# A change to a kernel

A Trainium2 kernel in raw Bass. Each change is traced through the code before it is run; then its result is given, and at the end why.

## The kernel

This version passes the check below. Parts that the changes do not touch are left out, as marked.

~~~python
from contextlib import ExitStack
import concourse.bass as bass
from concourse import mybir
F32 = mybir.dt.float32
I32 = mybir.dt.int32
I16 = mybir.dt.int16
BF16 = mybir.dt.bfloat16
F32R = mybir.dt.float32r
ALU = mybir.AluOpType
ACT = mybir.ActivationFunctionType
X = mybir.AxisListType.X
N, D = 6250, 16
EDGES, E = 200000, 200704
NP, NJ, JT = 6272, 56, 49
CH, T = 128, 1568
# ... lines 16 to 18 left out
TB0, NB0 = 8, 196
# ... lines 20 to 25 left out
NG, HG = 24, 8
# ... lines 27 to 45 left out
    def at(self, n):
        return self.sem, n + self.base
# ... lines 48 to 56 left out
    def on(self, d):
        return Blk(self.i, self.k + d, self.n, self.tb, self.u)
    def count(self, per, more):
        return self.i * (self.u * per) + (self.k * per + more)
# ... lines 61 to 64 left out
def due(count):
    return not isinstance(count, int) or count > 0
# ... lines 67 to 87 left out
def program(nc, io, out):
    ctx = ExitStack()
    with ctx:
# ... lines 91 to 99 left out
        def dram(name, shape, dt=F32):
            return nc.dram_tensor(name, shape, dt, kind="Internal").ap()
        V, S, PE, PO, SP = nc.vector, nc.scalar, nc.tensor, nc.gpsimd, nc.sync
        table8 = dram("node_table8", (NP, 8 * D))
        table9 = dram("node_table9", (NP, 9 * D))
        sums = dram("running_sums", (E + 8, D))
# ... lines 106 to 122 left out
        before = sb("chain_mask", [CH, CH])
# ... lines 124 to 146 left out
        PS = ctx.enter_context(nc.psum_tensor("PS", [128, 8, 512], F32))
# ... lines 148 to 176 left out
        dst_c = io["dst"].rearrange("(p t) -> p t", p=CH)
        ea8_c = io["edge_attr_8"].rearrange("(p t) f -> p t f", p=CH)
        src_c = io["src"].rearrange("(p t) -> p t", p=CH)
        dst_blocks = io["dst"].rearrange("(b t) -> b t", t=32)
# ... lines 181 to 189 left out
        def setup_sync():
# ... lines 191 to 196 left out
            SP.dma_start(xn[:, 0:48, :], io["x"][0:6144, :].rearrange("(j p) f -> p j f", p=128)).then_inc(*x_in.up(16))
            SP.dma_start(xn[0:N - 6144, 48, :], io["x"][6144:N, :]).then_inc(*x_in.up(16))
# ... lines 199 to 367 left out
        idx = [sb(f"idx{k}", [CH, TB0], I32, L) for k in range(U0)]
        flb = [sb(f"flb{k}", [CH, TB0, 3], F32, L) for k in range(U0)]
        h = [sb(f"h{k}", [CH, TB0, D], F32, L) for k in range(U0)]
        efT = [sb(f"efT{k}", [128, 2, CH], F32, L) for k in range(U0)]
        M = [sb(f"M{k}", [CH, TB0, C2], F32, L) for k in TWO]
        ST = [sb(f"ST{k}", [CH, 2, TB0, C2], F32, L) for k in range(U0)]
        minus = sb("minus_ident", [128, 128], F32, L)
        e2 = sb("e2", [CH, TB0, C2], F32, L)
        PX = [sb(f"PX{k}", [CH, 2, TB0, C2], F32, L) for k in range(U0)]
        wa = PS[0:CH, 0:2, :].rearrange("p b (t c) -> p (b t) c", c=C2)
        wm = PS[0:CH, 2:4, :].rearrange("p b (t c) -> p (b t) c", c=C2)
        below = PS[0:CH, 4:8, :].rearrange("p b (t c) -> p (b t) c", c=C2)
        cf = [sb(f"cf{k}", [CH, C2], F32, L) for k in TWO]
        SEARCH_PER, SEARCH_TAIL, SEARCH_VECTOR_TAIL = 2, 16, 8
        SEARCH_2 = U0 * (SEARCH_TAIL - SEARCH_VECTOR_TAIL) + 2
        found = ExitStack()
        g2 = sb("lasts_got", [128, JT, LASTS], I32, found)
        g3 = g2[:, :, :].rearrange("p j c -> p (j c)")[:, 0:JT * 32].rearrange("p (j c) -> p j c", c=32)
        def search_pool(js):
            if js[0] == 0:
                PO.wait_ge(*full_up.next())
                PO.nop(nofuse=True)
            for j in js:
                PO.indirect_dma_start(g2[:, j, :], None, io["dst_lasts"],
                                      bass.IndirectOffsetOnAxis(ap=at_i[0][:, j:j + 1], axis=0)).then_inc(*lasts_in.up(16))
        def search_pool_2(js):
            if js[0] == 0:
                PO.wait_ge(*block_up.next())
                PO.nop(nofuse=True)
            for j in js:
                PO.indirect_dma_start(g3[:, j, :], None, dst_blocks,
                                      bass.IndirectOffsetOnAxis(ap=at_i[1][:, j:j + 1], axis=0)).then_inc(*block_in.up(16))
        def search_vector():
            at_most = g2[:, :, :].bitcast(F32)
            V.wait_ge(*lasts_in.next(16 * JT))
            V.tensor_tensor(at_most, g2[:, :, :], bc(nid[:, :], LASTS, 2), ALU.is_le).then_inc(*vd.up())
            V.wait_ge(*vd.now())
            V.tensor_reduce(at_f[:, :], at_most, X, ALU.add).then_inc(*vd.up())
            V.wait_ge(*vd.now())
            V.scalar_tensor_tensor(out=at_f[:, :], in0=full[:, :], scalar=float(LASTS), in1=at_f[:, :],
                                   op0=ALU.mult, op1=ALU.add).then_inc(*vd.up())
            V.wait_ge(*vd.now())
            V.tensor_scalar(at_f[:, :], at_f[:, :], float(E // 32 - 1), None, ALU.min).then_inc(*vd.up())
            V.wait_ge(*vd.now())
            V.tensor_copy(at_i[1][:, :], at_f[:, :]).then_inc(*block_up.up())
        def count_in_blocks():
            at_most = g3.bitcast(F32)
            V.wait_ge(*block_in.next(16 * JT))
            V.tensor_tensor(at_most, g3, bc(nid[:, :], 32, 2), ALU.is_le).then_inc(*vd.up())
            V.wait_ge(*vd.now())
            V.tensor_reduce(has[:, :], at_most, X, ALU.add).then_inc(*vd.up())
            V.wait_ge(*vd.now())
            V.scalar_tensor_tensor(out=upto[:, 1:], in0=at_f[:, :], scalar=32.0, in1=has[:, :],
                                   op0=ALU.mult, op1=ALU.add).then_inc(*v2t.up())
        def search_vector_2():
            V.wait_ge(*t2v.next())
            V.tensor_tensor(has[:, :], upto[:, 1:], PS[:, 0, 0:JT], ALU.is_gt).then_inc(*vd.up())
            V.tensor_scalar(at_f[:, :], upto[:, 1:], -1.0 - E, None, ALU.add).then_inc(*vd.up())
            V.tensor_scalar(begin_f[:, :], PS[:, 0, 0:JT], -float(SKIP), None, ALU.add).then_inc(*vd.up())
            V.tensor_copy(first_idx[:, :], first_of[:, :]).then_inc(*vd.up())
            V.wait_ge(*vd.now())
            V.tensor_tensor(at_f[:, :], at_f[:, :], has[:, :], ALU.mult).then_inc(*vd.up())
            V.tensor_tensor(begin_f[:, :], begin_f[:, :], has[:, :], ALU.mult).then_inc(*vd.up())
            V.wait_ge(*vd.now())
            V.tensor_scalar(begin_idx[:, :], begin_f[:, :], float(SKIP), None, ALU.add).then_inc(*vd.up())
            V.tensor_scalar(end_idx[:, 0:JT], at_f[:, :], float(E), None, ALU.add).then_inc(*vd.up())
            V.wait_ge(*vd.now())
        def search_tensor():
            PE.wait_ge(*v2t.next())
            PE.matmul(PS[:, 0, 0:JT], down[0][:, :], upto[:, 1:], start=True, stop=False)
            PE.matmul(PS[:, 0, 0:JT], down[1][:, :], upto[:, 0:JT], start=False, stop=True).then_inc(*t2v.up())
        l_clear, w_in = signal("l0_cleared"), signal("l0_weights")
        l_ix = four("l_ix")
        l_in, l_fl, l_g, l_st, l_ms = four("l_in"), four("l_fl"), four("l_g"), four("l_st"), four("l_ms")
        l_wa, l_wm, l_e2, l_fw, l_bw, l_a = sem("l_wa"), sem("l_wm"), sem("l_e2"), sem("l_fw"), sem("l_bw"), sem("l_a")
# ... lines 443 to 450 stand in the diff
        m_rows_c = m_rows.rearrange("(p t) c -> p t c", p=CH)
        def l0_first_vector():
            V.tensor_scalar(minus[:, :], ident[:, :], -1.0, None, ALU.mult).then_inc(*l_clear.up())
            V.memset(waug[:, :], 0.0).then_inc(*l_clear.up())
            V.memset(M[1][:, TB0 - 1, :], 0.0).then_inc(*l_clear.up())
            V.memset(ST[U0 - 1][:, :, TB0 - 1, :], 0.0).then_inc(*l_clear.up())
            V.wait_ge(*l_clear.now())
        def l0_first_sync():
            SP.wait_ge(*l_clear.next(4))
            for q in range(4):
                for o, w, b in ((0, "L0_gnn_W_attn", "L0_gnn_b_attn"), (C2, "L0_gnn_W_msg", "L0_gnn_b_msg")):
                    SP.dma_start(waug[32 * q:32 * q + D, o:o + C2], io[w]).then_inc(*w_in.up(16))
                    SP.dma_start(waug[32 * q + D:32 * q + D + 1, o:o + C2], io[b].rearrange("(a n) -> a n", a=1))\
                        .then_inc(*w_in.up(16))
            SP.wait_ge(*w_in.now())
        def l0_sync():
            def load_sources(b):
                if due(n := b.slot(16 * TB0, 0)):
                    SP.wait_ge(l_g[b.k], n)
                    SP.nop(nofuse=True)
                SP.dma_start(idx[b.k][:, :], src_c[:, b.cols()]).then_inc(l_ix[b.k], 16)
            def load_in(b):
                if due(n := b.on(-U0).count(2, 2)):
                    SP.wait_ge(l_wm, n)
                    SP.nop(nofuse=True)
                SP.dma_start(efT[b.k][:, :, :], io["edge_attr_16_t"][:, bass.ds(b.i * (2 * U0) + 2 * b.k, 2), :])\
                    .then_inc(l_in[b.k], 16)
            def load_fl(b):
                if due(n := b.on(-U0).count(TB0, TB0)):
                    SP.wait_ge(l_s, n)
                    SP.nop(nofuse=True)
                SP.dma_start(flb[b.k][:, :, :], flags[:, b.cols(), :]).then_inc(l_fl[b.k], 16)
            def store_sums(b):
                SP.wait_ge(l_s, b.count(TB0, TB0))
                SP.nop(nofuse=True)
                for c in TWO:
                    SP.dma_start(s_rows_c[c][:, b.cols(), :], ST[b.k][:, c, :, :]).then_inc(l_st[b.k], 16)
            def store_maxima(b):
                SP.wait_ge(l_bw, b.count(TB0 - 1, TB0 - 1))
                SP.nop(nofuse=True)
                SP.dma_start(m_rows_c[:, b.cols(), :], M[b.k % 2][:, :, :]).then_inc(l_ms[b.k], 16)
            def first(b):
                for k in range(3):
                    load_sources(b.on(k))
                load_in(b)
                load_fl(b)
                load_in(b.on(1))
            def body(b):
                if b.on(3).exists():
                    load_sources(b.on(3))
                if b.on(2).exists():
                    load_in(b.on(2))
                if b.on(1).exists():
                    load_fl(b.on(1))
                if b.on(-1).exists():
                    store_maxima(b.on(-1))
                if b.on(-2).exists():
                    store_sums(b.on(-2))
            def last(b):
                store_maxima(b)
                store_sums(b.on(-1))
                store_sums(b)
            loop(SP, body, NB0, TB0, first=first, last=last, u=U0)
            for k in range(U0):
                SP.wait_ge(l_st[k], 32 * NB0 // U0)
                SP.wait_ge(l_ms[k], 16 * NB0 // U0)
        def l0_pool():
            def gather(b):
                PO.wait_ge(l_ix[b.k], b.slot(16, 16))
                if due(n := b.on(-U0).count(1, 1)):
                    PO.wait_ge(l_t, n)
                    PO.nop(nofuse=True)
# ... lines 523 to 529 stand in the diff
                    n = U0 * b.i + b.k - (NB0 - U0 * SEARCH_TAIL)
                    if n < SEARCH_2 and SEARCH_PER * n < JT:
                        search_pool(range(SEARCH_PER * n, min(SEARCH_PER * n + SEARCH_PER, JT)))
                    m = n - SEARCH_2
                    if m >= 0 and SEARCH_PER * m < JT:
                        search_pool_2(range(SEARCH_PER * m, min(SEARCH_PER * m + SEARCH_PER, JT)))
            loop(PO, gather, NB0, TB0, u=U0, tail=SEARCH_TAIL)
# ... lines 537 to 581 stand in the diff
                for n in (3, 2, 1, 0):
                    less_maxima(b, n)
                search_tensor()
                weigh(b.on(-1), 1, 1)
                weigh(b, 0, 1)
                weigh(b, 1, 1)
            loop(PE, body, NB0, TB0, first=first, last=last, u=U0)
        def l0_scalar():
            def exp_half(b, half):
                S.wait_ge(l_le, b.count(2, 2 - half))
                if due(n := b.on(-U0).count(TB0, TB0)):
                    S.wait_ge(l_s, n)
# ... lines 594 to 604 stand in the diff
                act.then_inc(l_x, 1)
            loop(S, body, NB0, TB0, u=U0)
# ... lines 607 to 615 stand in the diff
            def forward(b, q):
# ... lines 617 to 630 stand in the diff
                if due(k := b.count(TB0 - 1, n)):
                    V.wait_ge(l_bw, k)
                V.scalar_tensor_tensor(out=m[:, q, :], in0=m[:, q + 1, :], scalar=flb[b.k][:, q, 2:3],
                                       in1=m[:, q, :], op0=ALU.add, op1=ALU.max).then_inc(l_bw, 1)
            def factor(b):
                V.wait_ge(l_bw, b.count(TB0 - 1, TB0 - 1))
                if due(n := b.on(-2).count(1, 1)):
                    V.wait_ge(l_q, n)
                V.scalar_tensor_tensor(out=cf[b.k % 2][:, :], in0=M[1 - b.k % 2][:, TB0 - 1, :],
                                       scalar=flb[b.k][:, 0, 0:1], in1=M[b.k % 2][:, 0, :],
                                       op0=ALU.add, op1=ALU.subtract).then_inc(l_a, 1)
            def exp_by_source(b):
                P = PX[b.k]
                V.wait_ge(l_ex, b.count(3, 3))
                if due(n := b.on(-U0).count(TB0, TB0)):
                    V.wait_ge(l_s, n)
                V.tensor_tensor(P[:, 1, 0:OWN, :].rearrange("p t (i o) -> p t i o", i=D),
                                P[:, 0, 0:OWN, :].rearrange("p t (i o) -> p t i o", i=D),
                                bc(h[b.k][:, 0:OWN, :], D, 3), ALU.mult).then_inc(l_t, 1)
            def carried(b):
                if due(n := b.slot(32, 0)):
                    V.wait_ge(l_st[b.k], n)
                V.wait_ge(l_ex, b.count(3, 3))
                if due(n := b.count(TB0, 0)):
# ... lines 655 to 678 stand in the diff
                if a:
                    backward(a, 0)
                if c:
# ... lines 682 to 688 stand in the diff
                    exp_by_source(c)
                if a:
                    backward(a, 3)
                if c:
# ... lines 693 to 717 stand in the diff
                    count_in_blocks()
            def last(b):
                backward(b, 0)
                carried(b.on(-1))
                backward(b, 1)
                exp_by_source(b.on(-1))
                for n in range(2, TB0 - 1):
                    backward(b, n)
                factor(b)
                for c in (b.on(-1), b):
# ... lines 728 to 739 stand in the diff
        l0_first_sync()
        nc.all_engine_barrier()
        l0_sync()
        l0_pool()
        l0_tensor()
        l0_scalar()
        l0_vector()
        nc.all_engine_barrier()
        found.close()
        end = TB0 - 1
        last_m, last_s = M[1][:, end, :], ST[U0 - 1][:, :, end, :]
        mT = [sb(f"mT{k}", [128, 3, CH + 1], F32, L) for k in TWO]
        w1 = sb("w1", [128, CH], F32, L)
        w2 = sb("w2", [128, CH], F32, L)
        rsc = sb("rsc", [128, CH], F32, L)
        inT = sb("inT", [128, 3, CH], F32, L)
        px = PX[0][:, :, :, :].rearrange("p a t c -> p (a t c)")
        carry, got, mt = px[:, 0:3 * C2], px[:, 3 * C2:6 * C2], px[:, 6 * C2:7 * C2]
        ea = px[:, 7 * C2:9 * C2].rearrange("p (a c) -> p a c", a=2)
        q_got, q_new, q_put = signal("rows_got"), signal("rows_merged"), signal("rows_put")
        def two_of(ap):
            return ap.rearrange("p (a c) -> p a c", a=2)
        def chain_tensor():
            for k in TWO:
                for c in range(3):
                    of = last_s[:, c - 1, 128 * k:128 * k + 128] if c else last_m[:, 128 * k:128 * k + 128]
                    PE.transpose(PS[:, c, 0:CH], of, ident[0:CH, 0:CH]).then_inc(*t2v.up())
                PE.wait_ge(*v2t.next(3))
                for c in range(3):
                    PE.transpose(PS[0:CH, 4 + c, 0:128], mT[k][:, c, 0:CH], ident[:, :]).then_inc(*t2v.up())
        def chain_scalar():
            for k in TWO:
                S.wait_ge(*v2s.next(2))
                S.activation(w1[:, :], w1[:, :], ACT.Exp).then_inc(*s2v.up())
                S.activation(w2[:, :], w2[:, :], ACT.Exp).then_inc(*s2v.up())
            S.wait_ge(*v2s.next(2))
            S.activation(ea[:, :, :], ea[:, :, :], ACT.Exp).then_inc(*s2v.up())
        def chain_pool():
            PO.indirect_dma_start(got[:, 0:C2], None, m_rows,
                                  bass.IndirectOffsetOnAxis(ap=patch_sum_src[:, 0:1], axis=0)).then_inc(*q_got.up(16))
            for c in TWO:
                PO.indirect_dma_start(got[:, C2 + c * C2:2 * C2 + c * C2], None, s_rows[c],
                                      bass.IndirectOffsetOnAxis(ap=patch_sum_src[:, 0:1], axis=0)).then_inc(*q_got.up(16))
            PO.wait_ge(*q_new.next())
            PO.nop(nofuse=True)
            for c in TWO:
                PO.indirect_dma_start(s_rows[c], bass.IndirectOffsetOnAxis(ap=patch_sum[:, 0:1], axis=0),
                                      got[:, C2 + c * C2:2 * C2 + c * C2], None, bounds_check=lim_s, oob_is_err=False)\
                    .then_inc(*q_put.up(16))
            PO.wait_ge(*q_put.now())
        def chain_vector():
            V.tensor_scalar(rsc[:, :], cc_row[:, :], BIG, -BIG, ALU.mult, ALU.add).then_inc(*vd.up())
            for k in TWO:
                V.memset(mT[k][:, :, :], 0.0).then_inc(*vd.up())
            for k in TWO:
                V.wait_ge(*t2v.next(3))
                V.wait_ge(*vd.now())
                V.tensor_copy(inT[:, :, :], PS[:, 0:3, 0:CH]).then_inc(*v2t.up())
                V.wait_ge(*v2t.now())
                V.tensor_tensor_scan(mT[k][:, 0, 1:], rsc[:, :], inT[:, 0, :], 0.0, ALU.add, ALU.max).then_inc(*vd.up())
# ... lines 800 to 835 left out
        def rows_pool():
            for k in range(7):
                for j in range(7):
                    for c in TWO:
                        PO.indirect_dma_start(rb[k][:, j, c * C2:c * C2 + C2], None, s_rows[c],
                                              bass.IndirectOffsetOnAxis(ap=end_idx[:, 7 * k + j:7 * k + j + 1], axis=0))\
                            .then_inc(r_in[k], 16)
        def rows_vector():
            for k in range(7):
                js = slice(7 * k, 7 * k + 7)
# ... lines 846 to 905 left out
        def times_tensor(more=False):
            PE.wait_ge(*bd_up.next())
            PE.wait_ge(*xT_up.next())
            for k in range(7):
                mm = PE.matmul(PS[:, 2 + k // 4, 128 * (k % 4):128 * (k % 4) + 128],
                               xT[:, 128 * k:128 * k + 128], blockdiag[:, :, :].rearrange("p g o -> p (g o)"), start=(not more or k % 4 == 0), stop=not more)
            mm.then_inc(*prod_up.up())
        def carried_tensor():
            for g in range(NPG):
                PE.wait_ge(*node_up.next())
                for j in range(4 * g, min(4 * g + 4, JT)):
                    mm = PE.matmul(prod_ps[:, D * j:D * j + D], node_of[g % 3][:, 128 * (j % 4):128 * (j % 4) + 128], carried[:, :],
                                   start=False, stop=(j in (31, JT - 1)))
                mm.then_inc(*node_used.up())
# ... lines 920 to 955 left out
        more = sb("more", [CH, 2, 8], F32, L)
# ... lines 957 to 966 left out
        def coef_sync():
            SP.dma_start(tyi[:, :], io["edge_type_8"].rearrange("(p t) -> p t", p=CH)).then_inc(*ty_in.up(16))
# ... lines 969 to 993 left out
        def coef_vector():
# ... lines 995 to 1013 left out
            for k, (row, of) in enumerate(((fr, last_of), (fr, first_of), (lr, last_of), (lr, first_of))):
                V.tensor_scalar(q_[k][:, :], row[:, :], of[:, 0:1], None, ALU.is_equal).then_inc(*vd.up())
# ... lines 1016 to 1156 left out
        def expand_tensor(R, x, wide):
# ... lines 1158 to 1160 left out
            for k in range(7):
# ... lines 1162 to 1164 left out
                for q in range(4):
                    mm = PE.matmul(PS[:, at + q, 0:2 * R * D], xT[:, 128 * k:128 * k + 128],
                                   wide[:, 2 * q:2 * q + 2, :].rearrange("p s n -> p (s n)"))
                mm.then_inc(*tab_ps.up())
# ... lines 1169 to 1195 left out
        def conv(no, name, edge, weights, always=None):
            L, early, expanding = ExitStack(), ExitStack(), ExitStack()
            both = always is not None
            R = 9 if both else 8
# ... lines 1200 to 1205 left out
            yr, yg, run, turned, kp, hot_ = [], [], [], [], [], []
# ... lines 1207 to 1217 left out
            def buffers():
                for k in TWO:
# ... lines 1220 to 1223 left out
                    turned.append(sb(f"{name}turned{k}", [CH, TBC, D], F32, L))
# ... lines 1225 to 1228 left out
            LAG = 2 if both else 1
# ... lines 1230 to 1240 left out
            def rows(b, half, from_):
                return from_[some(b, NG + 16 * half, 16), :].rearrange("(a t) c -> a (t c)", a=1).to_broadcast([128, 2048])
            def load_low(b, half):
                if not make:
                    return
                if due(n := b.on(-1).count(4 * KT, 2 * KT * half + 2 * KT)):
                    SP.wait_ge(*h_oh.at(n))
                    SP.nop(nofuse=True)
                SP.dma_start(rb2[half][:, :], rows(b, half, pick_b)).then_inc(h_rb[half].sem, 16)
            def load_high(b, half):
                if due(n := groups(b.on(-1), 4 * half + 4)):
                    SP.wait_ge(*h_mk.at(n))
                    SP.nop(nofuse=True)
                for h in TWO:
                    of = pick_a[h, some(b, NG + 16 * half, 16), :].rearrange("(a t) c -> a (t c)", a=1)
                    SP.dma_start(ra[half][64 * h:64 * h + 64, :], of.to_broadcast([64, 2048])).then_inc(h_ra[half].sem, 16)
# ... lines 1257 to 1269 left out
            def conv_sync():
                def store_sums(b):
                    SP.wait_ge(*c_tp.at(b.count(1, 1)))
                    SP.nop(nofuse=True)
                    SP.dma_start(sums_c[:, b.cols(), :], turned[b.k][:, :, :]).then_inc(c_st[b.k].sem, 16)
                def first(b):
                    for half in TWO:
                        load_low(b.on(1), half)
                        load_high(b.on(1), half)
# ... lines 1279 to 1293 left out
            def conv_pool():
                def gather(b):
# ... lines 1296 to 1300 left out
                    for q in range(NG):
# ... lines 1302 to 1307 left out
                        PO.indirect_dma_start(to, None, table, bass.IndirectOffsetOnAxis(ap=ix[b.k][:, q:q + 1], axis=0))\
                            .then_inc(c_g[b.k].sem, 16)
                loop(PO, gather, **LOOP)
            def conv_tensor():
                def pick_rows(b, q, m0, m1):
# ... lines 1313 to 1316 left out
                    for m in range(m0, m1):
# ... lines 1318 to 1321 left out
                        mm = PE.matmul(PS[:, 4 + q % 2, :], parts[:, n % 2, n // 2, :],
                                       hot_[q % 2][:, n // 2, :], start=(m == 0), stop=(m == PICKS - 1))
                    if m0 < m1 == PICKS:
                        mm.then_inc(h_g.sem, 1)
                def weigh_rows(b, q):
# ... lines 1327 to 1329 left out
                    for r in range(4):
                        mm = PE.matmul(weighed(q)[:, r, 0:R * D], mx[q % (1 + LAG)][:, 128 * r:128 * r + 128],
                                       every[:, 0:R, :].rearrange("p r o -> p (r o)"))
                    mm.then_inc(h_sel.sem, 1)
# ... lines 1334 to 1364 left out
            def conv_scalar():
# ... lines 1366 to 1384 left out
                def turn(b):
# ... lines 1386 to 1388 left out
                    S.activation(turned[b.k][:, :, :], run[b.k][:, :, :].rearrange("p f t -> p t f"), ACT.Copy)\
# ... lines 1390 to 1416 left out
            def conv_vector():
# ... lines 1418 to 1444 left out
                def scale_picked(b, q):
# ... lines 1446 to 1450 left out
                    ts = slice(NG - Y0 + 4 * q, NG - Y0 + 4 * q + 4)
                    V.tensor_tensor(yg[b.k][:, ts, 0:8 * D].rearrange("p t (r o) -> p t r o", r=8),
                                    weighed(q)[:, :, 0:8 * D].rearrange("p t (r o) -> p t r o", r=8),
                                    bc(co[b.k][:, ts, :], D, 3), ALU.mult).then_inc(c_pr.sem, 1)
                def scale_gathered(b, n):
                    ts = slice(4 * n, 4 * n + 4)
# ... lines 1457 to 1459 left out
                    prods = yg[b.k][:, ts, 0:8 * D].rearrange("p t (r o) -> p t r o", r=8)
                    V.tensor_tensor(prods, prods, bc(co[b.k][:, ts, :], D, 3), ALU.mult).then_inc(c_sc.sem, 1)
                def halve(b, ts, width):
                    y = yg[b.k]
                    V.tensor_tensor(y[:, ts, 0:width], y[:, ts, 0:width], y[:, ts, width:2 * width], ALU.add)\
                        .then_inc(c_tr.sem, 1)
                def by_feature(b, ts):
                    return run[b.k][:, :, ts].rearrange("p f t -> p t f")
# ... lines 1468 to 1472 left out
                def add_both(b, k):
# ... lines 1474 to 1476 left out
                    elif k in (6, 7, 8, 9, 14, 15, 16):
# ... lines 1478 to 1482 left out
                        halve(b, slice(8 * n, 8 * n + 8), 4 * D)
                    elif k in (10, 11, 17, 18):
                        n = k - 10 if k < 12 else k - 15
                        V.wait_ge(*c_tr.at(b.count(NTR, (2, 4, 9, 10)[n])))
                        halve(b, slice(14 * n, 14 * n + 14), 2 * D)
                    elif k in (12, 19):
                        n = (k - 12) // 7
                        V.wait_ge(*c_tr.at(b.count(NTR, 6 + 6 * n)))
                        halve(b, slice(28 * n, 28 * n + 28), D)
                    elif k in (13, 20):
# ... lines 1493 to 1499 left out
                        ts = slice(28 * n, 28 * n + 28)
                        V.tensor_tensor(by_feature(b, ts), y[:, ts, 0:D], y[:, ts, 8 * D:], ALU.add).then_inc(c_msg.sem, 1)
# ... lines 1502 to 1505 left out
                def add_typed(b, k):
                    y = yg[b.k]
                    if k == 0:
                        V.wait_ge(*c_g[b.k].at(b.slot(16 * NG, 16 * NG)))
                        run_free(b)
                        V.tensor_tensor(by_feature(b, slice(0, NG)), yr[b.k][:, :, :], bc(norm[:, some(b, 0, NG)], D, 2),
                                        ALU.mult).then_inc(c_msg.sem, 1)
                    elif k < 5:
                        V.wait_ge(*c_pr.at(groups(b, 2 * k)))
                        halve(b, slice(8 * k - 8, 8 * k), 4 * D)
                    elif k < 7:
                        n = k - 5
                        V.wait_ge(*c_tr.at(b.count(NTR, 2 + 2 * n)))
                        halve(b, slice(16 * n, 16 * n + 16), 2 * D)
                    elif k == 7:
                        V.wait_ge(*c_tr.at(b.count(NTR, 6)))
                        V.tensor_tensor(by_feature(b, slice(NG, TBC)), y[:, :, 0:D], y[:, :, D:2 * D], ALU.add)\
# ... lines 1523 to 1587 left out
            def ends_pool():
                for j in range(JT):
                    PO.indirect_dma_start(agg[:, j, :], None, sums,
                                          bass.IndirectOffsetOnAxis(ap=end_idx[:, j:j + 1], axis=0)).then_inc(s_agg, 16)
            def prepare():
# ... lines 1593 to 1596 left out
                for half in TWO:
                    load_low(b, half)
                    load_high(b, half)
# ... lines 1600 to 1651 left out
        def begin_pool():
            PO.wait_ge(*x_done.now())
            PO.nop(nofuse=True)
            for j in range(JT):
                PO.indirect_dma_start(x_first, bass.IndirectOffsetOnAxis(ap=begin_idx[:, j:j + 1], axis=0), xn[:, j, :], None,
# ... lines 1657 to 1659 left out
            PO.indirect_dma_start(chunk_x[:, :], None, x_rows, bass.IndirectOffsetOnAxis(ap=first_idx[:, 0:1], axis=0))\
                .then_inc(*x_put.up(16))
            PO.wait_ge(*x_put.now())
        def conv_by_source(wide):
            L = ExitStack()
            G, HT, HX = TB // 4, TB // 2, TB // 4
            GX = HX * D
# ... lines 1667 to 1693 left out
            dst_cols = io["dst"].rearrange("(p t) -> p t", p=CH)
# ... lines 1695 to 1742 left out
            def m_pool():
                def gather(b):
# ... lines 1745 to 1748 left out
                    for q in range(HT):
                        PO.indirect_dma_start(yg[b.k][:, q, :], None, table8,
                                              bass.IndirectOffsetOnAxis(ap=ix[b.k][:, q:q + 1], axis=0)).then_inc(m_g[b.k], 16)
                loop(PO, gather, NB, TB)
            def m_tensor():
                def turn_x(b):
# ... lines 1755 to 1757 left out
                    for h in TWO:
                        mm = PE.transpose(x_ps[:, 128 * h:128 * h + 128],
                                          xs[:, HX * h:HX * h + HX, :].rearrange("p t f -> p (t f)"), ident[:, :])
                    mm.then_inc(c_turn, 1)
                def rows_of(b, h):
# ... lines 1763 to 1766 left out
                    for t0, t1 in ((0, 4), (4, HX)):
                        mm = PE.matmul(y_ps(h)[:, t0 * 128:t1 * 128], xt[0:GX, h, :],
                                       wide[0:GX, t0:t1, :].rearrange("p t n -> p (t n)"))
                    mm.then_inc(c_y, 1)
                def spread(b, q):
                    PE.wait_ge(c_lhs, b.count(G, q + 1))
                    for two in TWO:
                        j = 2 * q + two
                        PE.wait_ge(c_wd, b.count(2 * G, j + 1))
                        for r in TWO:
                            for part in TWO:
                                for k in TWO:
                                    mm = PE.matmul(PS[:, 6 + k, 0:A7 // 2], lhs[(G * b.k + q) % 2][:, 2 * two + r, part, :],
                                                   hr[(2 * G * b.k + j) % 4][:, r, k * A7 // 2:(k + 1) * A7 // 2],
                                                   start=False, stop=False)
                        mm.then_inc(c_ag, 1)
# ... lines 1783 to 1855 left out
            def m_vector():
# ... lines 1857 to 1860 left out
                def carry_on(b):
# ... lines 1862 to 1871 left out
                    row = xr[b.k][:, :, :].rearrange("p f t -> p (f t)")
                    V.tensor_tensor_scan(row, kx[b.k][:, :, :].rearrange("p f t -> p (f t)"), row, 0.0, ALU.mult, ALU.add)\
                        .then_inc(c_fill, 1)
                def weigh(b, h):
                    if h == 0:
                        V.wait_ge(m_co[b.k], b.slot(16, 16))
                    if h < 2:
                        V.wait_ge(c_y, b.count(2, h + 1))
                        ts = slice(HT + HX * h, HT + HX * h + HX)
                        rows = y_ps(h).rearrange("p (t r o) -> p t r o", t=HX, r=8)
                    else:
                        V.wait_ge(m_g[b.k], b.slot(16 * HT, 16 * HT))
                        ts = slice(0, HT)
                        rows = yg[b.k][:, ts, :].rearrange("p t (r o) -> p t r o", r=8)
                    V.tensor_tensor(yg[b.k][:, ts, :].rearrange("p t (r o) -> p t r o", r=8), rows,
                                    bc(co[b.k][:, ts, :], D, 3), ALU.mult).then_inc(c_pr, 1)
# ... lines 1888 to 1914 left out
                def by_group(b, q):
# ... lines 1916 to 1920 left out
                    ts = slice(4 * q, 4 * q + 4)
                    V.tensor_tensor(lhs[(G * b.k + q) % 2][:, :, :, :].rearrange("p t r (a f) -> p (t r) a f", a=8),
                                    bc(mhl[b.k][:, ts, :, :].rearrange("p t r f -> p (t r) f"), 8, 2),
                                    bc(mkb[b.k][:, ts, :].rearrange("p t (r a) -> p (t r) a", r=2), D, 3), ALU.mult).then_inc(c_lhs, 1)
                def first(b):
                    carry_on(b)
                def body(b):
                    pv = b.on(-1) if b.on(-1).exists() else None
                    for q in range(G):
# ... lines 1930 to 1934 left out
                        if q in (0, 1, 2):
                            weigh(b, q)
# ... lines 1937 to 2012 left out
        def log_softmax_scalar():
            S.wait_ge(*soft_up.next())
            S.activation(tn[:, :, :], hn[:, :, :], ACT.Exp).then_inc(*exp_up.up())
# ... lines 2016 to 2018 left out
        typed_convs = [conv(n, f"r{n}", coefs, io["L1_gnn_" + W].rearrange("r i o -> i r o")) for n, W in enumerate(("W1", "W2"))]
        for n, (root, bias) in enumerate((("root1", "b1"), ("root2", "b2"))):
# ... lines 2021 to 2035 left out
            times_sync(io["L1_gnn_" + root])
            row_sync(io["L1_gnn_" + bias])
# ... lines 2038 to 2052 left out
        wide2 = expand_nodes("e2", xn, io["L2_gnn_W_msg_tp"], hold)
# ... lines 2054 to 2059 left out
        def update_sync():
            SP.dma_start(wu[:, :, :], io["L2_gnn_W_upd_tp"].rearrange("(a i) h k -> (i h) a k", a=2)).then_inc(*wu_in.up(16))
            times_sync(io["L2_gnn_W_msg_lin"])
            times_sync(io["L2_gnn_W_upd_lin"])
# ... lines 2064 to 2092 left out
        def update_tensor():
            PE.wait_ge(*wu_in.next(16))
            for n in range(STEPS + 1):
                if n < STEPS:
# ... lines 2097 to 2099 left out
                    for k in range(4):
                        mm = PE.transpose(turned_ps(n)[:, 128 * k:128 * k + 128], zu[n % 4][:, 128 * k:128 * k + 128], ident[:, :])
                    mm.then_inc(*zu_turned.up())
                if n:
                    PE.wait_ge(zt_up.sem, zt_at + n)
                    for k in range(4):
                        mm = PE.matmul(PS[:, 4 + k // 2, (n - 1) * D:n * D], zuT[(n - 1) % 4][:, k, :], wu[:, k % 2, :],
                                       start=(k % 2 == 0), stop=(k % 2 == 1))
                    mm.then_inc(*zu_used.up())
# ... lines 2109 to 2167 left out
        both_convs = [conv(2 + n, f"c{n}", ea8_c, io["L3_gnn_edge_w"][n, :, :].rearrange("j (i o) -> i j o", i=D),
                           io["L3_gnn_edge_b"][n, :].rearrange("(i o) -> i o", i=D)) for n in range(3)]
        for n in range(3):
            prepare, expand, whole = both_convs[n]
            if n == 0:
                prepare()
            expand(h3)
            whole()
            if n < 2:
                both_convs[n + 1][0]()
            times_sync(io["L3_gnn_root_w"][n, :, :])
            row_sync(io["L3_gnn_root_b"][n, :])
            turn_tensor(h3)
            times_tensor(more=True)
            aggregate_vector(2 + n)
            carried_tensor()
            if n < 2:
                row_sync(io["L3_gnn_bn_gamma"][n, :])
                batchnorm_vector()
                batchnorm_tensor()
                batchnorm_scalar()
                row_sync(io["L3_gnn_bn_beta"][n, :])
            relu_vector()
            h3 = hn
        done = signal("x_done")
        stored = again(pick_out)
        def predict_vector():
            turn_vector()
            times_vector()
            V.wait_ge(*row_up.next(16))
            V.tensor_tensor(hn[:, :, :], prod_ps.rearrange("p (j f) -> p j f", f=D), bc(row_b[:, :], NJ, 1), ALU.add)\
                .then_inc(*vd.up())
            layernorm_vector(xn, hn)
            V.wait_ge(*vd.now())
            V.nop().then_inc(*done.up())
        def predict_sync():
            times_sync(io["L3_gnn_pred_w"])
            row_sync(io["L3_gnn_pred_b"])
            SP.wait_ge(*done.next())
            SP.nop(nofuse=True)
            SP.dma_start(out[0:6144, :].rearrange("(j p) f -> p j f", p=128), xn[:, 0:48, :]).then_inc(*stored.up(16))
            SP.dma_start(out[6144:N, :], xn[0:N - 6144, 48, :]).then_inc(*stored.up(16))
            SP.wait_ge(*stored.now())
        predict_vector()
        predict_sync()
        turn_tensor(hn)
        times_tensor()
        layernorm_scalar()
NAMES = ['x', 'src', 'dst', 'edge_attr_16', 'edge_attr_8', 'edge_type_8',
         'L0_gnn_W_msg', 'L0_gnn_b_msg', 'L0_gnn_W_attn', 'L0_gnn_b_attn',
         'L1_gnn_W1', 'L1_gnn_root1', 'L1_gnn_b1', 'L1_gnn_W2', 'L1_gnn_root2', 'L1_gnn_b2',
         'L2_gnn_W_msg_tp', 'L2_gnn_W_msg_lin', 'L2_gnn_W_upd_tp', 'L2_gnn_W_upd_lin',
         'L3_gnn_edge_w', 'L3_gnn_edge_b', 'L3_gnn_root_w', 'L3_gnn_root_b',
         'L3_gnn_bn_gamma', 'L3_gnn_bn_beta', 'L3_gnn_pred_w', 'L3_gnn_pred_b']
def kernel(**inputs):
    import numpy as np
    import concourse.bacc as bacc
    from concourse.bass_utils import run_bass_kernel_spmd
    nc = bacc.Bacc("TRN2", target_bir_lowering=False, num_devices=1)
    arrays, io = {}, {}
    filler = {"src": 0, "dst": N, "edge_attr_16": 0, "edge_attr_8": 0, "edge_type_8": 0}
    for name in NAMES:
        arr = np.asarray(inputs[name])
        if name in filler:
            rest = np.full((E - EDGES,) + arr.shape[1:], filler[name], arr.dtype)
            arr = np.concatenate([arr, rest])
        if name == "edge_attr_16":
            turned = np.zeros((T // 4, 4, 32, CH), arr.dtype)
            turned[:, :, 0:D, :] = arr.reshape(CH, T // 4, 4, D).transpose(1, 2, 3, 0)
            turned[:, :, D, :] = 1
            name, arr = "edge_attr_16_t", turned.reshape(T // 4, 128, CH).transpose(1, 0, 2)
        arr = np.ascontiguousarray(arr)
        if name == "dst":
            lasts = np.ascontiguousarray(arr[31::32].reshape(CH, LASTS))
            arrays["in_dst_lasts"] = lasts
            io["dst_lasts"] = nc.dram_tensor("in_dst_lasts", lasts.shape, mybir.dt.from_np(lasts.dtype), kind="ExternalInput").ap()
        arrays["in_" + name] = arr
        io[name] = nc.dram_tensor("in_" + name, arr.shape, mybir.dt.from_np(arr.dtype), kind="ExternalInput").ap()
    out = nc.dram_tensor("out", (N, D), F32, kind="ExternalOutput").ap()
    program(nc, io, out)
    r = run_bass_kernel_spmd(nc, [arrays], core_ids=[0])
    return r.results[0]["out"]
~~~

## The check

Each version is built for the chip and then run in the instruction-level simulator with its race detector on. The run must end, and the outputs must be finite and agree with the reference within bounds. A version can fail by a data race, a semaphore race, a deadlock, NaN or inf, wrong values, a read of memory that it has not written, or a refusal by the build. The simulator fills memory that was never written with NaN and refuses most reads of bytes that still belong to an earlier tile.

## Change 1, to the kernel above

~~~diff
--- before.py
+++ after.py
@@ -443,8 +443,6 @@
         l_le = sem("l_le")
         l_x = sem("l_x")
         OWN = 4
-        def at(q):
-            return 2 * (q % 4) + q // 4
         l_ex, l_t, l_p, l_q, l_s = sem("l_ex"), sem("l_t"), sem("l_p"), sem("l_q"), sem("l_s")
         lim_s = PO.to_reg(E - 1)
         s_rows_c = [r[0:E, :].rearrange("(p t) c -> p t c", p=CH) for r in s_rows]
@@ -523,7 +521,7 @@
                     PO.wait_ge(l_x, n)
                 PO.nop(nofuse=True)
                 for q in range(TB0):
-                    PO.indirect_dma_start(h[b.k][:, at(q), :], None, io["x"],
+                    PO.indirect_dma_start(h[b.k][:, q, :], None, io["x"],
                                           bass.IndirectOffsetOnAxis(ap=idx[b.k][:, q:q + 1], axis=0))\
                         .then_inc(l_g[b.k], 16)
                 if isinstance(b.i, int) and b.i > 0:
@@ -537,45 +535,45 @@
         def l0_tensor():
             def weigh(b, half, message):
                 if message:
-                    if due(m := b.count(2, half)):
+                    if due(m := b.count(4, 2 * half)):
                         PE.wait_ge(l_p, m)
                 else:
                     PE.wait_ge(l_in[b.k], b.slot(16, 16))
-                    if due(m := b.count(2, 1 - half)):
+                    if due(m := b.count(2, half)):
                         PE.wait_ge(l_e2, m)
-                for q in (2 * half, 2 * half + 1, 2 * half + 4, 2 * half + 5):
+                for q in range(4 * half, 4 * half + 4):
                     row = 32 * (q % 4)
-                    mm = PE.matmul((wm if message else wa)[:, at(q) - 4 * half, :], efT[b.k][row:row + D + 1, q // 4, :],
+                    mm = PE.matmul((wm if message else wa)[:, q - 4 * half, :], efT[b.k][row:row + D + 1, q // 4, :],
                                    waug[row:row + D + 1, C2 * message:C2 * message + C2])
                 mm.then_inc(l_wm if message else l_wa, 1)
             def put_back(b, n):
-                PE.wait_ge(l_e2, b.count(2, 2 - n // 2))
+                PE.wait_ge(l_e2, b.count(2, 1 + n // 2))
                 if due(m := b.on(-1).count(3, 2 - n // 2)):
                     PE.wait_ge(l_ex, m)
                 PE.matmul(PS[0:CH, 4 + n, :], ident[:, :], e2[:, 2 * n:2 * n + 2, :], start=True, stop=False)
             def less_maxima(b, n):
-                PE.wait_ge(l_bw, b.count(TB0 - 1, TB0 - 1 - n))
-                mm = PE.matmul(PS[0:CH, 4 + n, :], minus[:, :], M[b.k % 2][:, n::4, :], start=False, stop=True)
+                PE.wait_ge(l_bw, b.count(TB0 - 1, TB0 - 1 - 2 * n))
+                mm = PE.matmul(PS[0:CH, 4 + n, :], minus[:, :], M[b.k % 2][:, 2 * n:2 * n + 2, :], start=False, stop=True)
                 if n % 2 == 0:
                     mm.then_inc(l_le, 1)
             def first(b):
-                weigh(b, 1, 0)
+                weigh(b, 0, 0)
             def body(b):
                 a = b.on(-1) if b.on(-1).exists() else None
                 c = b.on(-2) if b.on(-2).exists() else None
-                weigh(b, 0, 0)
                 if a:
                     less_maxima(a, 3)
-                if c:
-                    weigh(c, 1, 1)
+                weigh(b, 1, 0)
                 if a:
                     less_maxima(a, 2)
                     less_maxima(a, 1)
                     less_maxima(a, 0)
-                for n in (3, 2, 1, 0):
+                if c:
+                    weigh(c, 1, 1)
+                for n in range(4):
                     put_back(b, n)
                 if b.on(1).exists():
-                    weigh(b.on(1), 1, 0)
+                    weigh(b.on(1), 0, 0)
                 if a:
                     weigh(a, 0, 1)
             def last(b):
@@ -594,11 +592,13 @@
                 S.activation(PX[b.k][:, 0, 4 * half:4 * half + 4, :], below[:, 4 * half:4 * half + 4, :], ACT.Exp).then_inc(l_ex, 1)
             def body(b):
                 exp_half(b, 1)
-                exp_half(b, 0)
-                S.wait_ge(l_a, b.count(1, 1))
-                S.activation(cf[b.k % 2][:, :], cf[b.k % 2][:, :], ACT.Exp).then_inc(l_ex, 1)
-                S.wait_ge(l_ex, b.count(3, 3))
                 for t in range(OWN, TB0):
+                    if t == OWN:
+                        S.wait_ge(l_ex, b.count(3, 1))
+                    if t == OWN + 1:
+                        exp_half(b, 0)
+                        S.wait_ge(l_a, b.count(1, 1))
+                        S.activation(cf[b.k % 2][:, :], cf[b.k % 2][:, :], ACT.Exp).then_inc(l_ex, 1)
                     for i in range(D):
                         act = S.activation(PX[b.k][:, 1, t, D * i:D * i + D], PX[b.k][:, 0, t, D * i:D * i + D], ACT.Copy,
                                            scale=h[b.k][:, t, i:i + 1])
@@ -607,9 +607,9 @@
         def l0_vector():
             def logits(b, half):
                 ts = slice(4 * half, 4 * half + 4)
-                if half == 1:
+                if half == 0:
                     V.wait_ge(l_g[b.k], b.slot(16 * TB0, 16 * TB0))
-                V.wait_ge(l_wa, b.count(2, 2 - half))
+                V.wait_ge(l_wa, b.count(2, 1 + half))
                 V.tensor_tensor(e2[:, ts, :].rearrange("p t (i o) -> p t i o", i=D),
                                 wa[:, :, :].rearrange("p t (i o) -> p t i o", i=D),
                                 bc(h[b.k][:, ts, :], D, 3), ALU.mult).then_inc(l_e2, 1)
@@ -617,14 +617,16 @@
                 m = M[b.k % 2]
                 if q == 0:
                     V.wait_ge(l_fl[b.k], b.slot(16, 16))
-                    V.wait_ge(l_e2, b.count(2, 2))
+                    V.wait_ge(l_e2, b.count(2, 1))
                     if due(n := (b2 := b.on(-2)).slot(16, 16)):
                         V.wait_ge(l_ms[b2.k], n)
+                if q == 4:
+                    V.wait_ge(l_e2, b.count(2, 2))
                 if due(n := b.count(TB0, q)):
                     V.wait_ge(l_fw, n)
                 prev = m[:, q - 1, :] if q else M[1 - b.k % 2][:, TB0 - 1, :]
                 V.scalar_tensor_tensor(out=m[:, q, :], in0=prev, scalar=flb[b.k][:, q, 0:1],
-                                       in1=e2[:, at(q), :], op0=ALU.add, op1=ALU.max).then_inc(l_fw, 1)
+                                       in1=e2[:, q, :], op0=ALU.add, op1=ALU.max).then_inc(l_fw, 1)
             def backward(b, n):
                 q, m = TB0 - 2 - n, M[b.k % 2]
                 V.wait_ge(l_fw, b.count(TB0, TB0))
@@ -655,24 +657,24 @@
                     V.wait_ge(l_s, n)
                 V.tensor_tensor(ST[b.k][:, :, 0, :], ST[(b.k - 1) % U0][:, :, TB0 - 1, :],
                                 bc(cf[b.k % 2][:, :], 2, 1), ALU.mult).then_inc(l_q, 1)
-            def messages(b, half):
-                ts = slice(4 * half, 4 * half + 4)
+            def messages(b, n):
+                ts = slice(2 * n, 2 * n + 2)
                 P = PX[b.k]
                 V.wait_ge(l_t, b.count(1, 1))
-                if half:
+                if n == 2:
                     V.wait_ge(l_x, b.count(1, 1))
-                V.wait_ge(l_wm, b.count(2, half + 1))
-                V.tensor_tensor(P[:, 1, ts, :], wm[:, :, :], P[:, 1, ts, :], ALU.mult).then_inc(l_p, 1)
+                V.wait_ge(l_wm, b.count(2, n // 2 + 1))
+                V.tensor_tensor(P[:, 1, ts, :], wm[:, 2 * (n % 2):2 * (n % 2) + 2, :], P[:, 1, ts, :], ALU.mult).then_inc(l_p, 1)
             def sum_step(b, q):
                 s, P = ST[b.k], PX[b.k]
-                V.wait_ge(l_p, b.count(2, 1 if q < 2 else 2))
+                V.wait_ge(l_p, b.count(4, q // 2 + 1))
                 if q == 0:
                     V.wait_ge(l_q, b.count(1, 1))
-                    V.tensor_tensor(s[:, :, 0, :], s[:, :, 0, :], P[:, :, at(0), :], ALU.add).then_inc(l_s, 1)
+                    V.tensor_tensor(s[:, :, 0, :], s[:, :, 0, :], P[:, :, 0, :], ALU.add).then_inc(l_s, 1)
                 else:
                     V.wait_ge(l_s, b.count(TB0, q))
                     V.scalar_tensor_tensor(out=s[:, :, q, :], in0=s[:, :, q - 1, :], scalar=flb[b.k][:, q, 1:2],
-                                           in1=P[:, :, at(q), :], op0=ALU.mult, op1=ALU.add).then_inc(l_s, 1)
+                                           in1=P[:, :, q, :], op0=ALU.mult, op1=ALU.add).then_inc(l_s, 1)
             def body(b):
                 a = b.on(-1) if b.on(-1).exists() else None
                 c = b.on(-2) if b.on(-2).exists() else None
@@ -682,7 +684,7 @@
                     carried(c)
                 if a:
                     backward(a, 1)
-                logits(b, 1)
+                logits(b, 0)
                 if a:
                     backward(a, 2)
                 if c:
@@ -693,25 +695,42 @@
                     messages(c, 0)
                 if a:
                     backward(a, 4)
-                logits(b, 0)
+                if c:
+                    sum_step(c, 0)
                 if a:
                     backward(a, 5)
                 if c:
-                    sum_step(c, 0)
+                    sum_step(c, 1)
                 if a:
                     backward(a, 6)
                 forward(b, 0)
                 if a:
                     factor(a)
                 if c:
-                    sum_step(c, 1)
+                    messages(c, 1)
                 forward(b, 1)
                 if c:
-                    messages(c, 1)
-                for q in range(2, TB0):
-                    forward(b, q)
-                    if c:
-                        sum_step(c, q)
+                    sum_step(c, 2)
+                forward(b, 2)
+                if c:
+                    sum_step(c, 3)
+                forward(b, 3)
+                logits(b, 1)
+                if c:
+                    messages(c, 2)
+                forward(b, 4)
+                if c:
+                    sum_step(c, 4)
+                forward(b, 5)
+                if c:
+                    sum_step(c, 5)
+                    messages(c, 3)
+                forward(b, 6)
+                if c:
+                    sum_step(c, 6)
+                forward(b, 7)
+                if c:
+                    sum_step(c, 7)
                 if isinstance(b.i, int) and b.i == NB0 // U0 - SEARCH_VECTOR_TAIL and b.k == 0:
                     search_vector()
                 if isinstance(b.i, int) and b.i == NB0 // U0 - 1 and b.k == U0 - 1:
@@ -728,12 +747,10 @@
                     if c.k == b.k:
                         exp_by_source(c)
                         carried(c)
-                    messages(c, 0)
-                    sum_step(c, 0)
-                    sum_step(c, 1)
-                    messages(c, 1)
-                    for q in range(2, TB0):
-                        sum_step(c, q)
+                    for n in range(4):
+                        messages(c, n)
+                        sum_step(c, 2 * n)
+                        sum_step(c, 2 * n + 1)
             loop(V, body, NB0, TB0, last=last, u=U0, head=2, tail=SEARCH_VECTOR_TAIL)
             search_vector_2()
         l0_first_vector()
~~~

### Trace

1. Hunks in order.
- `at(q)` is removed, so all slot indices become plain `q`.
- The gather writes `h[b.k][:, q, :]`.
- `weigh`: the `l_p` wait becomes `count(4, 2*half)` and the `l_e2` wait `count(2, half)`. The four matmuls become `q in range(4*half, 4*half+4)` into `wa` (banks 0-1) or `wm` (banks 2-3).
- `put_back` and `less_maxima`: new `l_e2` and `l_bw` counts, and `M` slice `2n:2n+2` (banks 4-7).
- Tensor `first` and `body` are reordered.
- Scalar body: `exp_half(b, 0)` and the `cf` Exp move inside the `t` loop, with an `l_ex` wait of `count(3, 1)`.
- `logits`, `forward`: half order swapped, and an `l_e2` wait added at `q == 4`.
- `messages` is split in four (`l_p` four per block), and the `sum_step` counts follow.
- Vector `body` and `last` are reordered.

2. Matmul placement in the passing code. `wa = PS[0:CH, 0:2, :].rearrange("p b (t c) -> p (b t) c", c=C2)`. `C2` is not printed, but `(i o)` with `i=D` and the slices `D*i:D*i+D` for `i` in `range(16)` give `C2 = 256`. A bank holds 512 fp32, so slots 0,1 lie in bank 0 and slots 2,3 in bank 1. With the old half 0, `q = 0,1,4,5`, rows are `32*(q%4) = 0,32,0,32` and slots `at(q) = 0,2,1,3`. Bank 0 received only row 0 and bank 1 only row 32. With the old half 1, `q = 2,3,6,7`, rows are 64,96,64,96 and `at(q)-4 = 0,2,1,3`, again one row tile per bank. The removed `at` did exactly that separation.

3. Matmul placement after the change. `first` calls `weigh(b, 0, 0)` for block 0, with `q = 0,1,2,3`.
- q=0: `efT[0:17, 0, :]`, row 0, slot 0, bank 0, columns 0:256.
- q=1: `efT[32:49, 0, :]`, row 32, slot 1, bank 0, columns 256:512.
- q=2: row 64, slot 2, bank 1.
- q=3: row 96, slot 3, bank 1.
Each has K = 17 and writes partitions `0:CH`, all four quadrants. Half 1 gives the same rows and slots, and `wm` repeats it in banks 2-3.

4. Does anything order q=0 against q=1? The waits in `weigh` all stand before the `for q` loop, and `then_inc` is attached only to the last `mm`. No semaphore or drain lies between the four. The Trainium skill, "TensorE: Matmul & The Clock Gate", says matmuls start and end in program order, but those on different row groups run concurrently, a few nanoseconds apart. Queue order therefore does not separate their writes in time. The Trainium skill, "PSUM — Partial Sum Buffer", says different row tiles cannot access one bank at the same time, that software must synchronize them, and that two such writes into one bank and quadrant raise the collision error at four or more fp32 columns. Here each writes 256 columns. This is a PSUM bank conflict between row tiles 0 and 32 in bank 0, present in the first tensor instructions of the loop and in every `weigh`.

5. `wa` reuse through `l_e2` and `l_wa`. Per block the increments come in order half 0, half 1. `weigh(b,0,0)` waits `l_e2 >= 2b`, which is `logits(b-1,1)` done (none for b=0). `logits(b,0)` waits `l_wa >= 2b+1`. `weigh(b,1,0)` waits `l_e2 >= 2b+1`, and `logits(b,1)` waits `l_wa >= 2b+2`. For b=195 the values are 390, 391, 391, 392. Writer and reader alternate strictly.

6. `e2` reuse. `logits(b+1,0)` overwrites slots 0:4, last read by `put_back(b,0..1)`. It waits on `weigh(b+1,0,0)`, which follows all four `put_back(b,n)` on the tensor queue, and matmuls complete in order. `put_back(b,n)` waits `2b+1+n//2`, the half that wrote slots `2n:2n+2`. The vector reads in `forward` are covered by `l_e2 >= 2b+1` at q=0 and `2b+2` at q=4.

7. `l_ex` order. Per block it is still half 1 (3b+1), half 0 (3b+2), `cf` (3b+3). `put_back(b,n)` for n=0,1 waits `count(3,2)` of block b-1, the read of banks 4-5, and for n=2,3 waits `count(3,1)`, the read of banks 6-7. The scalar Copy at t=4..7 reads `PX[:, 0, t]`, written by half 1, under `S.wait_ge(l_ex, b.count(3, 1))`. `l_x` still fires on the last Copy.

8. `less_maxima(b,n)` reads `M` rows 2n and 2n+1. `backward(b,j)` writes row `6-j` and brings `l_bw` to 7b+j+1, so row 2n needs `7-2n`: n=3 gives 1, n=2 gives 3, n=1 gives 5, n=0 gives 7. These match `TB0-1-2*n`. `l_le` rises at n=2 (banks 7,6, half 1) and n=0 (half 0), as `count(2, 2-half)` expects. The pairs `put_back` start=True and `less_maxima` start=False keep one group per bank.

9. `wm` reuse. `weigh(c,0,1)` waits `l_p >= 4c`, all reads of block c-1. `messages(c,0)` and `(c,1)` read bank 2 then bank 3 under `l_wm >= 2c+1`. `weigh(c,1,1)` waits `4c+2`, and `messages(c,2..3)` wait `2c+2`, with `l_x` at n=2 preceding n=3 on the same queue. `sum_step(c,q)` waits `4c+q//2+1`, the call that wrote slot q. These counts agree.

10. Is there a wait cycle in a middle trip? Tensor order: `less_maxima(a,3)` needs `backward(a,0)`, `weigh(b,1,0)` needs `logits(b,0)`, `less_maxima(a,0)` needs `backward(a,6)`, `weigh(c,1,1)` needs `messages(c,1)`, and `put_back(b,2)` needs `logits(b,1)`. On the vector queue each of these comes earlier than the instruction that needs the tensor result: `logits(b,1)` after `logits(b,0)`, `messages(c,2)` after `messages(c,1)`. `carried(c)` needs `l_ex >= 3c+3`, which needs `less_maxima(c,0)` and `factor(c)` from the previous trip. `messages(c,2)` needs `l_x` of block c, which depends on the same earlier work. `put_back(b,0)` needs `exp_half(a,0)`, which follows `l_x` of c on the scalar queue and `less_maxima(a,0)`. No cycle forms.

11. The tail. Tensor `last` runs `less_maxima`, `search_tensor` (bank 0, behind `v2t` from `count_in_blocks`, which follows `logits(195,1)`), then `weigh(194,1,1)` waiting `l_p >= 778`. Vector `last` reaches 778 after `messages(194,1)`, then waits `l_wm >= 390` for n=2. `weigh(195,0,1)` waits 780 and `weigh(195,1,1)` waits 782, both reached in that order. The definitions of `loop`, `slot` and `U0` are left out.

12. Values. With `at` gone, `h`, `wa`, `e2`, `M`, `PX` and `efT[:, q // 4, :]` with row `32*(q%4)` all index the same edge q, so the arithmetic is unchanged. No tile is added, and no operand changes engine or memory.

13. Weighing. The semaphore counts close in steps 5 to 11 and the indices agree in step 12. One fault remains, from step 4: adjacent matmuls of row tiles 0 and 32, and of 64 and 96, write one PSUM bank with no wait between them. It is in the instruction stream on every schedule and is met at `weigh(b, 0, 0)` of block 0. The forecast is a failure by PSUM bank conflict, reported as a data race.

Verdict before the run: it fails with a data race (chance of passing: 14 in 100).

### Result

The version failed with a data race.

~~~text
PsumBankConflict: PSUM bank conflict (core 0): PE WRITE(PS) and the earlier PE WRITE(PS) both use PSUM bank 0, partitions 0-31, and nothing orders them: the earlier instruction is PE instruction #43 and engine PE is only synchronized with PE instructions through #42. PSUM collision: two Tensor Engine matmuls from different row tiles (stationary operands at SBUF partitions 0 and 32, tiling mode 32x128) write the same PSUM bank quadrant (partitions 0-127 and 0-127) without ordering. The PE array runs different row tiles of one tiling mode concurrently; on trn2 this is NRT error 1004 (PSUM_COLLISION) at 4 or more fp32 columns per matmul and silently wrong sums at 1-2 columns.
Prior Instruction I-3027 :  PE Matmult wait:S[l_in0]>=16 out=[dt.float32@PS_set:[[4096, 128], [1, 256]]] in=[dt.float32@waug_set:[[512, 17], [1, 256]], dt.float32@efT0_set:[[256, 17], [1, 128]]] start_tensor_calc=True stop_tensor_calc=True tile_size=(32, 128) tile_position=(0, 0) 
Current Instruction I-3028 :  PE Matmult out=[dt.float32@PS_set+256:[[4096, 128], [1, 256]]] in=[dt.float32@waug_set+16384:[[512, 17], [1, 256]], dt.float32@efT0_set+8192:[[256, 17], [1, 128]]] start_tensor_calc=True stop_tensor_calc=True tile_size=(32, 128) tile_position=(32, 0) 
~~~

## Trying a fix

Step 4 found it. Instructions I-3027 and I-3028 are q=0 and q=1 of `weigh(b, 0, 0)`: positions (0, 0) and (32, 0), `PS_set` and `PS_set+256`, bank 0. To keep the plain slot order and add no wait, each bank's two edges get one row tile here: the host layout and `weigh` pair them.

~~~diff
--- before.py
+++ after.py
@@ -543,6 +543,6 @@
                         PE.wait_ge(l_e2, m)
                 for q in range(4 * half, 4 * half + 4):
-                    row = 32 * (q % 4)
-                    mm = PE.matmul((wm if message else wa)[:, q - 4 * half, :], efT[b.k][row:row + D + 1, q // 4, :],
+                    row = 32 * (q // 2)
+                    mm = PE.matmul((wm if message else wa)[:, q - 4 * half, :], efT[b.k][row:row + D + 1, q % 2, :],
                                    waug[row:row + D + 1, C2 * message:C2 * message + C2])
                 mm.then_inc(l_wm if message else l_wa, 1)
@@ -2251,5 +2251,5 @@
         if name == "edge_attr_16":
             turned = np.zeros((T // 4, 4, 32, CH), arr.dtype)
-            turned[:, :, 0:D, :] = arr.reshape(CH, T // 4, 4, D).transpose(1, 2, 3, 0)
+            turned[:, :, 0:D, :] = arr.reshape(CH, T // 8, 4, 2, D).transpose(1, 3, 2, 4, 0).reshape(T // 4, 4, D, CH)
             turned[:, :, D, :] = 1
             name, arr = "edge_attr_16_t", turned.reshape(T // 4, 128, CH).transpose(1, 0, 2)
~~~

Half 0 uses row 0 for bank 0 and row 32 for bank 1; half 1 uses 64 and 96. Across halves, `l_wa` with `l_e2`, and `l_wm` with `l_p`, order reuse. Edge 8B+2r+c moves to column 2B+c, row group r, matching `weigh`; sizes and counts stay. The risks are an unprinted reader of `edge_attr_16_t` and a schedule fault that the first message hid. Steps 5 to 11 find none, so passing is likely. Chance of passing: 86 in 100.

The patched version passed the check.

The pass confirms the cause: with each bank's two edges on one row tile, no PSUM conflict or other fault is reported; the patched version was not run on a chip. It cures the fault, adds no wait, and keeps the plain slot order and the halved and quartered schedule. It gives up the old host layout of `edge_attr_16_t`. The `weigh` and host edits were tested only together.

## Why change 1 failed

The deciding rule comes from the Trainium skill, "PSUM — Partial Sum Buffer": different row tiles may not write one bank at once, and software must order them. Before the change, `at(q)` kept one row tile per bank in each `weigh` call, and the semaphore waits ordered one call after the next.

A chip would be harmed: at 256 columns the skill and the message both give error 1004 (not run on a chip).

The trace in hindsight. The forecast of the trace was right. Step 4 decided it, on the placements of steps 2 and 3.

Step 2 inferred `C2 = 256`, which `[1, 256]` in the message confirms. Steps 5 to 11 rested on left-out `loop`, `slot` and `U0`. The patched version keeps those waits and passes the simulator, which supports them there only. The conflict of rows 64 and 96 in bank 1, and its repeat in `wm`, never came to a message of its own; the patched version removes both.

To carry over. When a change reorders or removes an index map around matmuls whose operands start at partitions 0, 32, 64 and 96, list row tile, tiling mode, PSUM bank and output quadrants for each matmul, and check that no two row tiles of one tiling mode write one bank and quadrant unless a wait or an explicit drain holds the later matmul until the earlier has completed.
